# A change to a kernel

A Trainium2 kernel in raw Bass. Each change is traced through the code before it is run; then its result is given, and at the end why.

## The inputs

From the reference program:

~~~python
kernel_name = 'mk_adaln_ffn_d4_seqx_r8_746b77'
~~~

The reference program's inputs, by name, type and shape:

~~~text
x: float32 [64, 32, 512]
itok_B_8_3872: int32 [64]
itok_B_1_14: int32 [64]
itok_B_0_7: int32 [64]
itok_B_9_3973: int32 [64]
L0_cond_log_dt: float32 [32]
L0_cond_C: float32 [32, 64, 2]
L0_cond_log_A_real: float32 [32, 64]
L0_cond_A_imag: float32 [32, 64]
L0_cond_D: float32 [32]
L0_ffn_weight_fp8: float8_e4m3fn [512, 512]
L0_ffn_weight_scale: float32 [1]
L1_cond_weight: float32 [16, 512, 512]
L1_ffn_w1: float32 [1376, 512]
L1_ffn_w2: float32 [1376, 512]
L1_ffn_w3: float32 [512, 1376]
L2_cond_W: float32 [512, 512]
L2_cond_Wr: float32 [8, 512]
L2_cond_A: float32 [8, 16, 512]
L2_cond_B: float32 [8, 512, 16]
L2_ffn_Wq: float32 [64, 512]
L2_ffn_Wr: float32 [48, 64]
L2_ffn_aux_keys: float32 [128, 64]
L2_ffn_aux_values: float32 [128, 512]
L2_ffn_Wvd: float32 [32, 512]
L2_ffn_Wvu: float32 [512, 32]
L2_ffn_Wu1: float32 [128, 512]
L2_ffn_bu1: float32 [128]
L2_ffn_Wu2: float32 [1, 128]
L2_ffn_bu2: float32 [1]
L2_ffn_gate_w1: float32 []
L2_ffn_gate_bias: float32 []
L2_ffn_log_rel: float32 [128]
L3_cond_conv_w: float32 [1, 1, 5]
L3_ffn_W: float32 [512, 512]
L3_ffn_b: float32 [512]
L3_ffn_A: float32 [512, 32]
L3_ffn_Bmat: float32 [32, 512]
L3_ffn_LiMEs: float32 [8, 32]
~~~

## The kernel

This version passes the check below. Parts that the changes do not touch are left out, as marked.

~~~python
import numpy as np
import concourse.bass as bass
from concourse import mybir
from contextlib import ExitStack
f32 = mybir.dt.float32
f16 = mybir.dt.float16
bf16 = mybir.dt.bfloat16
i32 = mybir.dt.int32
u8 = mybir.dt.uint8
u16 = mybir.dt.uint16
ALU = mybir.AluOpType
ACT = mybir.ActivationFunctionType
AX = mybir.AxisListType
P = 128
NB, S, D = 64, 32, 512
TOK = NB * S
DC = D // P
TB = 4
TW = TOK // TB
NT = TW // P
TT = TOK // P
MODES = 64
# ... lines 23 to 27 left out
ADAPT = 16
GB = 4
GX = 3
GA = 3
NGR = (NB + ADAPT * (GB - 1)) // GB
HID = 1376
HCH = [min(P, HID - P * c) for c in range((HID + P - 1) // P)]
NH = len(HCH)
E, R = 8, 16
BOT, RDIM, NSLOT, VB = 64, 48, 128, 32
RANK = 32
BLK = 64
HALF = 1408
# ... lines 41 to 76 left out
def build(nc, A, out):
    ctx = ExitStack()
    with ctx:
        def sb(name, shape, dt=f32):
            return ctx.enter_context(nc.sbuf_tensor(name, shape, dt))
        ps = ctx.enter_context(nc.psum_tensor("ps", [P, 8, 512], f32))
        kpad = nc.dram_tensor("kpad", [S, KROW], f32, kind="Internal")
        xkeep = nc.dram_tensor("xkeep", [P, DC, TOK], f32, kind="Internal")
        X = sb("X", [P, DC, TOK])
        Yp = sb("Yp", [P, DC * TOK + GB * S])
        Up = sb("Up", [P, DC, TOK + (GB - 1) * S])
        yf = Yp[:, 0:DC * TOK]
# ... lines 89 to 91 left out
        T = sb("T", [P, 2, GH, D])
        tf = T[:, :, :, :].rearrange("p a b c -> p (a b c)")
        W1T = sb("W1T", [P, DC * HID])
        W2T = sb("W2T", [P, DC * HID])
        W3T = sb("W3T", [P, NH, D])
        w1f, w2f = W1T[:, :], W2T[:, :]
# ... lines 98 to 100 left out
        HL, HR = 64, HCH[-1] - 64
        wl0 = (NH - 1) * DC * P
        both = [wf[:, wl0 + o * 2 * HL:wl0 + (o + 1) * 2 * HL] for wf, o in ((w1f, 0), (w1f, 1), (w1f, 2), (w2f, 0))]
        rest = w2f[:, wl0 + 2 * HL:wl0 + 2 * HL + DC * 2 * HR].rearrange("p (k m h) -> p k m h", k=DC, m=2)
# ... lines 105 to 113 left out
        NTR = LC + 2 * LA
# ... lines 115 to 117 left out
        n0 = S * NTR
# ... lines 119 to 149 left out
        order = sb("order", [1, NB + ADAPT + 1 + NGR], i32)
# ... lines 151 to 182 left out
        lim = sb("lim", [E, RANK])
        limT = sb("limT", [RANK, E])
        lim4 = sb("lim4", [E, DC * RANK])
        cw = sb("cw", [P, 5])
        lc_i = sb("lc_i", [P, 1], i32)
        ilen = sb("ilen", [P, 2])
        sg = [yf[:, (DC * TOK // TW - 2 + i) * TW:(DC * TOK // TW - 1 + i) * TW] for i in range(2)]
        in_y = [yf[:, i * TW:(i + 1) * TW] for i in range(DC * TOK // TW - 2)]
        in_x = [X[:, i // TB, i % TB * TW:(i % TB + 1) * TW] for i in range(DC * TB)]
        in_t = [tf[:, i * TW:(i + 1) * TW] for i in range(4)]
# ... lines 193 to 199 stand in the diff
        slots, kept_x = {}, []
        for i, n in enumerate(UPS):
            if i >= T_FIRST:
                slots[n] = in_t.pop(0)
            elif n[0] == 0:
                slots[n] = in_y.pop(0)
            elif n[0] == 1 or n[0] == 2 and n[1] < DC * TB - NH:
                slots[n] = in_x.pop(0)
                kept_x.append(n)
            elif n[0] == 2 and n[1] < NH - 3:
                slots[n] = in_y.pop()
# ... lines 211 to 219 stand in the diff
            free[0] += n
            assert free[0] <= DC * TOK
            return uf[0:parts, a:a + n]
        def tiles(n, k, parts=P):
            return cut(n * k, parts).rearrange("p (t k) -> p t k", t=n)
        ha, hgx, qT, gu = cut(512), cut(512), cut(512, BOT + 1), cut(512)
# ... lines 226 to 234 left out
        vf = above[:, :, :].rearrange("p a b -> p (a b)").bitcast(f32)
        v2 = vf[:, 0:D]
        v2T = vf[:, D:2 * D].rearrange("p (c k) -> p c k", c=DC)
        rk = vf[0:RDIM, 2 * D:2 * D + NSLOT]
        wrn = vf[0:RDIM, 2 * D + NSLOT:2 * D + NSLOT + BOT]
        PR = w1f[:, 0:TT * NSLOT].rearrange("p (t k) -> p t k", t=TT)
# ... lines 241 to 247 stand in the diff
        diag = w2f[hi64, 2048:4096]
        sl, lg3, pr3, mk3, tp3, tm3 = (w2f[:, 4096 + 128 * i:4096 + 128 * i + k * 8].rearrange("p (t k) -> p t k", t=8)
                                       for i, k in enumerate([16, 8, 8, 8, 8, 8]))
        ss3 = w2f[:, 4864:4864 + 8 * 6].rearrange("p (a t) -> p a t", t=8)
        mx2, gm2 = w2f[:, 4928:4930], w2f[:, 4932:4934]
        gex = [w3f[(0 if i % 2 else YM):(YM if i % 2 else P), i // 2 * TW:(i // 2 + 1) * TW] for i in range(TB)]
# ... lines 254 to 256 left out
        yd = yf[hi64, 0:TOK]
        G = yf[:, TOK:2 * TOK]
        tmp = [yf[:, 2 * TOK + i * TW:2 * TOK + (i + 1) * TW] for i in range(2)]
        zq = yf[:, 0:TOK]
        results = [region[:, i * TW:(i + 1) * TW] for region, k in
                   ((w1f, 4), (tf, 4), (rawf, 4), (yf[:, 3 * TOK + 2 * TW:], 2), (vf, 2)) for i in range(k)]
        zg = yf[0:2 * E, 3 * TOK:3 * TOK + TOK // 2]
        var = sb("var", [P, TT, 2])
        lv = sb("lv", [P, TT])
        lvs = sb("lvs", [P, 2])
        lrn = sb("lrn", [P, TT])
# ... lines 268 to 274 stand in the diff
                p_prep a_v1 p_v2 p_lg d_gl a_ge d_gate p_ha a_ha p_gx d_hg p_c2 a_c2 g_xc
                p_tr d_st p_q a_q p_gup a_gu p_lr a_lr p_sc d_am a_pr a_lv p_lv a_sg d_un a_gt
                d_pn p_pt a_pt p_aux d_x3 p_za a_zt d_yd d_ys a_yg d_gex p_gb a_g d_zg p_sl d_mx g_mx d_lg3 a_e3 d_th a_mk
                d_w3 p_wt a_wt p_pm d_zp p_o d_o""".split():
            s[n] = ctx.enter_context(nc.semaphore(n))
        block = ctx.enter_context(nc.Block())
        UNITS = [(1, c) for c in range(NH)] + [(3, q) for q in range(4)]
        NU = len(UNITS)
        LEV = len(BOUNDS)
        PARTS = LEV * NU
# ... lines 285 to 290 left out
        QB = np.cumsum([0] + [2 if k == 1 else (NH + 3) // 4 for k, _ in UNITS]).tolist()
# ... lines 292 to 300 left out
        def normed(eng, u):
            if u == 0:
                eng.wait_ge(s["g_nrm"], 1)
            else:
                eng.wait_ge(s["d_nrm"], u)
        QBANK = [6 + i % 2 if i < QB[2] else 4 + i % 4 for i in range(QB[NU])]
# ... lines 307 to 326 left out
        def quant_dests(u):
            kind, c = UNITS[u]
            out_, n = [], QB[u]
            if kind == 1:
                h = HCH[c]
                for m, wf in enumerate((w1f, w2f)):
                    src = ps[:, QBANK[n + m], :].rearrange("p (c h) -> p c h", c=DC)
                    if c < NH - 1:
                        out_.append([(chunk(wf, c), src[:, :, 0:h])])
                    else:
                        three = w1f[:, wl0:wl0 + 6 * HL].rearrange("p (c m h) -> p c m h", c=3, m=2)
                        out_.append([(three[:, :, m, :], src[:, 0:3, 0:HL]),
                                     (both[3][:, m * HL:(m + 1) * HL], src[:, 3, 0:HL]),
                                     (rest[:, :, m, :], src[:, :, HL:h])])
                return out_
            g, q = c // 2, c % 2
            rows = slice(g * 2 * P + q, (g + 1) * 2 * P, 2)
            for m, c0 in enumerate(range(0, NH, 4)):
                k = min(4, NH - c0)
                whole = sum(HCH[c0 + i] == P for i in range(k))
                src = ps[:, QBANK[n + m], :].rearrange("p (c r) -> p c r", c=4)
                pairs = [(W3T[:, c0:c0 + whole, rows], src[:, 0:whole, :])]
                if whole < k:
                    r = HCH[c0 + k - 1]
# ... lines 351 to 358 stand in the diff
            return slice(tb * TW + t * P, tb * TW + (t + 1) * P)
        @block.sync
        def _(sp):
            halves = [slice(half * MODES, (half + 1) * MODES) for half in range(2)]
            sp.dma_start(sm[:, 0, :], A["log_dt"].partition_broadcast(P)).then_inc(s["l_s4"], 16)
            for r in halves:
                sp.dma_start(sm[r, 1, :], A["log_A_real"]).then_inc(s["l_s4"], 16)
                sp.dma_start(sm[r, 2, :], A["A_imag"]).then_inc(s["l_s4"], 16)
            sp.dma_start(cst[:, :], A["const"]).then_inc(s["l_cst"], 16)
            for r in halves:
                sp.dma_start(sm[r, 3, :], A["C_re"]).then_inc(s["l_s5"], 16)
                sp.dma_start(sm[r, 4, :], A["C_im"]).then_inc(s["l_s5"], 16)
            sp.dma_start(leni[:, 0, :], A["len0"].partition_broadcast(P)).then_inc(s["l_len"], 16)
            sp.dma_start(leni[:, 1, :], A["len3"].partition_broadcast(P)).then_inc(s["l_len"], 16)
            sp.dma_start(w0u, A["w0"].bitcast(u8).rearrange("(c p) o -> p c o", p=P)).then_inc(s["l_w0"], 16)
            sp.dma_start(wsc[:, :], A["w0scale"].partition_broadcast(P)).then_inc(s["l_w0"], 16)
            sp.wait_ge(s["g_dsk"], 1)
            for q in range(4):
                sp.dma_start(sm[q * 32:q * 32 + 1, 5, 0:HQ], A["Dskip"][q * HQ:(q + 1) * HQ].rearrange("(a h) -> a h", a=1)
                             ).then_inc(s["l_dsk"], 16)
            for c in range(DC):
                sp.dma_start(uc[:, c, :], A["xconv"][c]).then_inc(s["l_u"], 16)
            def load_unit(u):
                kind, c = UNITS[u]
                if u >= 2:
                    sp.wait_ge(s["m_ready"], 15 * (u - 1))
# ... lines 385 to 391 left out
                else:
                    g, q = c // 2, c % 2
                    o = q * (2 * HID - HALF)
                    for k in range(2):
                        cols = slice(k * HALF // 2, (k + 1) * HALF // 2)
# ... lines 397 to 399 left out
            sp.dma_start(X[:, :, :], A["xT"].rearrange("(c p) n -> p c n", p=P)).then_inc(s["l_x"], 16)
            kv = kpad.ap()
            sp.wait_ge(s["d_zp0"], 1)
            sp.dma_start(kv[:, 0:PAD], zpad).then_inc(s["l_kpz"], 16)
# ... lines 404 to 407 left out
            sp.wait_ge(s["l_kpz"], 16)
# ... lines 409 to 421 left out
            def keep(tb):
                sp.wait_ge(s["d_x1"], (tb + 1) * DC)
                sp.dma_start(xkeep.ap()[:, :, tok(tb)], X[:, :, tok(tb)]).then_inc(s["l_keep"], 16)
            def load_adapter(a):
                w = a % NWS
                if w == 2:
                    sp.dma_start(w3f[:, 2 * DC * D:2 * DC * D + (DC - 1) * D].rearrange("p (c o) -> p c o", c=DC - 1),
                                 A["wa"][a][0:(DC - 1) * P, :].rearrange("(c p) o -> p c o", p=P)).then_inc(s["l_wa2"], 16)
                    sp.dma_start(wb, A["wa"][a][(DC - 1) * P:, :]).then_inc(s["l_wa2"], 16)
# ... lines 431 to 458 left out
            for u in units_between(K_AD[-1 - NWS], PARTS):
                if u + 2 < NU:
                    load_unit(u + 2)
            sp.wait_ge(s["m_ready"], 15 * NU)
            for dst, name in ((l2a, "l2a"), (l2u, "wu1"), (l2q, "wq"), (wvd, "wvd")):
                sp.dma_start(dst, A[name].rearrange("(c p) o -> p c o", p=P)).then_inc(s["l_late"], 16)
            sp.dma_start(l2b, A["l2b"]).then_inc(s["l_late"], 16)
            sp.wait_ge(s["p_qt"], QB[NU])
            sp.wait_ge(s["p_gu"], TB * NH)
# ... lines 468 to 483 stand in the diff
            for oc in range(DC):
                sp.dma_start(zq[oc * RANK:(oc + 1) * RANK, :], zt[ZA:YM, :]).then_inc(s["l_zq"], 16)
            for n in range(TB * DC):
                tb, oc = n // DC, n % DC
                sp.wait_ge(s["d_o"], n + 1)
                sp.dma_start(out[oc * P:(oc + 1) * P, tok(tb)], results[n]).then_inc(s["l_out"], 16)
            sp.wait_ge(s["l_out"], 16 * TB * DC)
        @block.gpsimd
        def _(pool):
            nc.gpsimd.memset(sm[:, 5, :], 0.0).then_inc(s["g_dsk"], 1)
            nc.gpsimd.memset(kdk, 0.0).then_inc(s["g_dsk"], 1)
            pool.dma_start(idc_i[:, :], A["ids"].rearrange("(n a) -> n a", a=1)).then_inc(s["l_ids"], 16)
            pool.dma_start(idr_i[:, :], A["ids"].partition_broadcast(NB)).then_inc(s["l_ids"], 16)
            for dst, src in ((l2r[:, :, :], A["wr"].rearrange("(c p) o -> p c o", p=P)), (rq48[:, :], A["wrq"]),
# ... lines 498 to 508 left out
                pool.dma_start(dst, src).then_inc(s["l_sml"], 16)
            for q in range(4):
                src = A["lang"][q]
                pool.dma_start(lan_i[q * S:(q + 1) * S, :], src.partition_broadcast(S)).then_inc(s["l_sml"], 16)
            pool.wait_ge(s["l_dsk"], 64)
            pool.wait_ge(s["g_dsk"], 2)
            nc.gpsimd.tensor_copy(kdk[:, :, 0], sm[:, 5, 0:HQ]).then_inc(s["g_dsk"], 1)
            h, w = unit_shape(0)
            pool.wait_ge(s["d_rmx"], 1)
            r = raw[0:h, 0, 0:w].rearrange("p (n k) -> p n k", k=BLK)
            nc.gpsimd.tensor_tensor(r, r, rmax[0:h, 0:w // BLK].unsqueeze(2).to_broadcast([h, w // BLK, BLK]),
                                    ALU.mult).then_inc(s["g_nrm"], 1)
            pool.wait_ge(s["d_ord"], 1)
            g0 = GX + GA
            first = [pool.value_load(order[0:1, g0 + i:g0 + i + 1], min_val=0, max_val=NB - 1) for i in range(14)]
            pool.wait_ge(s["d_x1"], TB * DC)
            pool.sem_inc(s["g_xs"], g0 - GB + 1)
            for i, b in enumerate(first):
                pool.tensor_copy(Y[:, :, (g0 + i) * S:(g0 + i + 1) * S], X[:, :, bass.ds(b * S, S)]).then_inc(s["g_xs"], 1)
            with pool.Fori((g0 + 14) // 4, NB // 4) as t:
                bs = [pool.value_load(order[0:1, bass.ds(t * 4 + i, 1)], min_val=0, max_val=NB - 1) for i in range(4)]
                for i, b in enumerate(bs):
                    pool.tensor_copy(Y[:, :, bass.ds(t * (4 * S) + i * S, S)], X[:, :, bass.ds(b * S, S)]).then_inc(s["g_xs"], 1)
# ... lines 532 to 538 stand in the diff
                    for i, b in enumerate(bs):
# ... lines 540 to 546 stand in the diff
                pool.wait_ge(s["p_c2"], tb + 1)
                nc.gpsimd.tensor_tensor(X[:, :, tok(tb)], X[:, :, tok(tb)], Y[:, :, tok(tb)], ALU.add
                                        ).then_inc(s["g_xc"], 1)
            pool.wait_ge(s["d_mx"], 1)
            nc.gpsimd.partition_all_reduce(gm2, mx2, P, bass.bass_isa.ReduceOp.absmax).then_inc(s["g_mx"], 1)
        NSML = 16 * 20
        @block.scalar
        def _(act):
# ... lines 555 to 562 left out
            def level(m):
# ... lines 564 to 566 left out
                if m >= 2:
                    act.wait_ge(s["m_used"], m - 1)
                nc.scalar.activation(above[0:h, m % 2, 0:w], raw[0:h, u % 2, 0:w], ACT.Relu,
                                     scale=STEEP, bias=cst[0:h, C_BND + i:C_BND + i + 1]).then_inc(s["m_ready"], 1)
            def evac_quant(u):
                for m, pairs in enumerate(quant_dests(u)):
                    act.wait_ge(s["p_qt"], QB[u] + m + 1)
                    for dst, src in pairs:
                        last = nc.scalar.activation(dst, src, ACT.Copy)
                    last.then_inc(s["a_qt"], 1)
# ... lines 577 to 589 left out
            for i, b in enumerate(first):
                act.activation(Y[:, :, (GX + i) * S:(GX + i + 1) * S], X[:, :, bass.ds(b * S, S)], ACT.Copy
                               ).then_inc(s["a_xs"], 1)
            evac_quant(1)
            for a in range(ADAPT):
                for k in parts_of(K_AD, a, K_FFN0[-1]):
                    level(k)
                lo, hi = bounds[a:a + 2]
                with act.If(lo < hi), act.Fori(lo, hi) as g:
                    t = act.value_load(order[0:1, bass.ds(g + (NB + ADAPT + 1), 1)], min_val=0, max_val=NB - 1)
                    act.wait_ge(s["p_ad"], g + 2)
                    act.wait_ge(s["ad_out"], g + NG)
                    act.activation(Up[:, :, bass.ds(t * S, GB * S)],
                                   gslot[:, bass.ds(g % NG, 1), :, :].rearrange("p a c n -> p (a c) n"),
# ... lines 604 to 613 stand in the diff
                    level(k)
                act.wait_ge(s["p_gu"], n + 1)
                if n >= 2:
                    act.wait_ge(s["d_h"], n - 1)
                if c < NH - 1:
                    nc.scalar.activation(sg[n % 2][0:h, :], ps[0:h, n % 2, :], ACT.Silu).then_inc(s["a_silu"], 1)
                else:
                    if tb % 2 == 0:
                        nc.scalar.activation(sg[n % 2][0:2 * HR, :], ps[2 * HR:4 * HR, 2 + n % 2, :], ACT.Silu)
# ... lines 623 to 630 stand in the diff
            nc.scalar.activation(rk, ps[0:RDIM, 4, 0:NSLOT], ACT.Copy, scale=float(RDIM ** -0.5)).then_inc(s["a_rk"], 1)
            nc.scalar.activation(wrn, ps[0:RDIM, 4, NSLOT:NSLOT + BOT], ACT.Copy).then_inc(s["a_rk"], 1)
            act.wait_ge(s["p_w16"], 1)
            nc.scalar.activation(wz[:, :, E:2 * E], ps[:, 6, 0:DC * E].rearrange("p (c e) -> p c e", c=DC),
                                 ACT.Copy).then_inc(s["a_w16"], 1)
            act.wait_ge(s["p_v2"], 1)
            nc.scalar.activation(v2, ps[:, 7, :], ACT.Copy).then_inc(s["a_v2"], 1)
# ... lines 638 to 644 stand in the diff
                if tb:
                    act.wait_ge(s["p_lg"], tb)
                nc.scalar.activation(lgT, ps[:, 1, 0:P], ACT.Copy).then_inc(s["a_lgt"], 1)
            def rank_in(tb):
                act.wait_ge(s["p_ha"], tb + 1)
                if tb:
                    act.wait_ge(s["d_hg"], tb)
                nc.scalar.activation(ha, ps[:, 0, :], ACT.Copy).then_inc(s["a_ha"], 1)
# ... lines 653 to 656 left out
            act.wait_ge(s["p_va"], 1)
            nc.scalar.activation(va, ps[:, 3, 0:P], ACT.Copy).then_inc(s["a_va"], 1)
            for tb in range(TB):
# ... lines 660 to 662 left out
                nc.scalar.activation(Y[:, :, tok(tb)], ps[:, 4:8, :], ACT.Copy).then_inc(s["a_c2"], 1)
# ... lines 664 to 669 left out
                nc.scalar.activation(qT[0:BOT, TW // 2:], ps[BOT:, 1, 0:TW // 2], ACT.Copy).then_inc(s["a_q"], 1)
# ... lines 671 to 673 left out
                nc.scalar.activation(lrn[:, tb * NT:(tb + 1) * NT], ps[:, 5, 0:NT], ACT.Copy).then_inc(s["a_lr"], 1)
# ... lines 675 to 687 left out
            def turned(tb):
                act.wait_ge(s["p_pt"], tb + 1)
                nc.scalar.activation(PT[:, tok(tb)], ps[:, 4 + tb % 2, :], ACT.Copy).then_inc(s["a_pt"], 1)
            def slices(tb):
                act.wait_ge(s["p_za"], tb + 1)
                nc.scalar.activation(zt[:, tok(tb)], ps[0:YM, tb, :], ACT.Copy).then_inc(s["a_zt"], 1)
# ... lines 694 to 701 left out
            for tb in range(TB):
                act.wait_ge(s["p_gb"], tb + 1)
                nc.scalar.activation(G[:, tok(tb)], ps[:, tb % 2, :], ACT.Copy).then_inc(s["a_g"], 1)
# ... lines 705 to 708 left out
            for k in range(2):
                act.wait_ge(s["p_wt"], k + 1)
                nc.scalar.activation(wT[:, k * 512:(k + 1) * 512], ps[0:E, k, :], ACT.Copy).then_inc(s["a_wt"], 1)
        @block.tensor
        def _(pe):
            def mm(o, l, r, start, stop, **kw):
                return nc.tensor.matmul(o, l, r, start=start, stop=stop, **kw)
            pe.wait_ge(s["d_pp"], 1)
            pe.wait_ge(s["d_kz"], 1)
# ... lines 718 to 722 left out
            pe.wait_ge(s["l_cst"], 16)
# ... lines 724 to 726 left out
            mm(ps[0:1, 5, NB:NB + ADAPT + 1], ones[0:NB, 0:1], oneh[:, NB:], True, True).then_inc(s["p_ord"], 1)
            def turn_unit(u):
                kind, c = UNITS[u]
# ... lines 730 to 743 left out
                for m, group in enumerate(groups):
                    if free_bank(n + m):
                        pe.wait_ge(s["a_qt"], free_bank(n + m))
# ... lines 747 to 753 left out
            pe.wait_ge(s["l_u"], 16 * DC)
# ... lines 755 to 771 left out
            for n in range(TB * DC):
                tb, oc = n // DC, n % DC
# ... lines 774 to 787 left out
            for a in range(ADAPT):
                lo, hi = bounds[a:a + 2]
                pe.wait_ge(s[f"l_wa{a % NWS}"], WSINC[a % NWS] * (a // NWS + 1))
                with pe.If(lo < hi), pe.Fori(lo, hi) as g:
                    t = pe.value_load(order[0:1, bass.ds(g + (NB + ADAPT + 1), 1)], min_val=0, max_val=NB - 1)
                    pe.wait_ge(s["d_xs"], GX)
                    pe.wait_ge(s["a_xs"], GA)
                    pe.wait_ge(s["ad_out"], g + 1)
                    pe.wait_ge(s["g_xs"], t + 1)
# ... lines 797 to 804 left out
            pe.wait_ge(s["ad_out"], hi + NG)
            def up(n):
                tb, c = UPS[n]
                h = HCH[c]
                if tb == 0:
                    pe.wait_ge(s["a_qt"], QB[c + 1])
                if n >= 2:
                    pe.wait_ge(s["d_h"], n - 1)
                if c == NH - 1:
                    if tb % 2 == 0:
                        for k in range(DC):
                            for m in (1, 0):
                                for j in range(2):
                                    o = (2 * (1 - m) + j) * HR
                                    mm(ps[o:o + HR, 2 + n % 2, :], rest[:, k, m, :], Up[:, k, tok(tb + j)], k == 0, k == DC - 1)
                    for k in range(DC):
                        last = mm(ps[:, n % 2, :], both[k], Up[:, k, tok(tb)], k == 0, k == DC - 1)
                    last.then_inc(s["p_gu"], 1)
                    return
                for wf, bk in ((w1f, n % 2), (w2f, 2 + n % 2)):
# ... lines 825 to 852 stand in the diff
            def prepare_values():
                pe.wait_ge(s["a_v1"], 1)
                mm(ps[:, 7, :], v1, wvu, True, True)
                for c in range(DC):
                    last = mm(ps[:, 5, c * NSLOT:(c + 1) * NSLOT], wvu[:, c * P:(c + 1) * P], v1, True, True)
                last.then_inc(s["p_v2"], 1)
                pe.wait_ge(s["a_rk"], 2)
                mm(ps[0:BOT, 4, 256:256 + NSLOT], wrn, rk, True, True).then_inc(s["p_rke"], 1)
            for n in range(TB * NH):
                up(n)
# ... lines 863 to 874 stand in the diff
                    pe.wait_ge(s["a_q"], tb - 1)
                for c in range(DC):
                    for t in range(NT):
                        last = mm(ps[32 * t:32 * t + E, 1, 0:P], l2r[:, c, :], X[:, c, tile(tb, t)], c == 0, c == DC - 1)
                last.then_inc(s["p_lgt"], 1)
            def rank_in(tb):
                for c in range(DC):
                    last = mm(ps[:, 0, :], l2a[:, c, :], X[:, c, tok(tb)], c == 0, c == DC - 1)
                last.then_inc(s["p_ha"], 1)
            def turn_logits(tb):
                pe.wait_ge(s["a_lgt"], tb + 1)
# ... lines 886 to 897 left out
            for tb in range(TB):
                for oc in range(DC):
                    if tb:
                        if oc == 0:
                            pe.wait_ge(s["a_gu"], tb)
                        if oc == 1:
                            pe.wait_ge(s["a_lr"], tb)
                        if oc == 2:
                            pe.wait_ge(s["d_am"], tb)
                    else:
                        pe.wait_ge(s["a_kk"], 1)
                        pe.wait_ge(s["a_w16"], 1)
                        pe.wait_ge(s["a_v2"], 2)
                    for c in range(DC):
# ... lines 912 to 917 stand in the diff
                    last.then_inc(s["p_va"], 1)
                pe.wait_ge(s["d_gate"], tb + 1)
                if tb:
                    pe.wait_ge(s["d_st"], NT * tb)
                for t in range(NT):
# ... lines 923 to 940 left out
                pe.wait_ge(s["a_lgt"], min(tb + 2, TB))
# ... lines 942 to 950 left out
                for t in range(NT):
                    if t == 0:
                        pe.wait_ge(s["d_st"], NT * tb) if tb else pe.wait_ge(s["a_va"], 1)
# ... lines 954 to 961 left out
                pe.wait_ge(s["d_ak"], 1)
# ... lines 963 to 971 left out
            def slices_aux(tb):
                pe.wait_ge(s["a_pt"], tb + 1)
                mm(ps[:, tb, :], va, PT[:, tok(tb)], False, True).then_inc(s["p_za"], 1)
# ... lines 975 to 984 left out
            mm(ps[:, 5, 8:9], ones[:, :], lvs[:, 0:1], True, True).then_inc(s["p_lv"], 1)
# ... lines 986 to 992 left out
            def aux(n):
                tb, oc = n // DC, n % DC
                if n >= 4:
                    pe.wait_ge(s["d_x3"], n - 3)
                mm(ps[:, BANKS_AUX[n % 4], :], v2[:, oc * P:(oc + 1) * P], PT[:, tok(tb)], True, True).then_inc(s["p_aux"], 1)
            for n in range(2 * DC):
                aux(n)
            pe.wait_ge(s["l_l3w"], 16)
            def base(n):
                tb, oc = n // DC, n % DC
# ... lines 1003 to 1006 left out
                elif n < 6:
                    pe.wait_ge(s["d_x3"], TB * DC - 4 + BANKS_AUX.index(BANKS3[n]) + 1)
# ... lines 1009 to 1014 left out
            def spread_gates(tb):
# ... lines 1016 to 1021 left out
                for k, half in ((0, slice(YM, P)), (1, slice(0, YM))):
                    mm(ps[:, k, :], ones[half, :], gex[tb + k], True, True).then_inc(s["p_gb"], 1)
# ... lines 1024 to 1028 left out
            def lift(n):
                tb, oc = n // DC, n % DC
                pe.wait_ge(s["d_zp"], tb + 1)
                g = slice(oc * RANK, (oc + 1) * RANK)
                mm(ps[:, BANKS3[n % 8], :], bm4[g, :], zq[g, tok(tb)], False, True).then_inc(s["p_o"], 1)
# ... lines 1034 to 1065 left out
        def _(dve):
# ... lines 1067 to 1149 left out
            lo, hi = slice(0, MODES), slice(MODES, P)
# ... lines 1151 to 1193 left out
            def level(m):
# ... lines 1195 to 1204 left out
                dve.wait_ge(s["m_ready"], m + 1)
                src = above[0:h, m % 2, 0:w]
                if i == 0:
                    V.tensor_scalar(ac, src, float(STEPS[0]), float(NF4[0]), ALU.min, ALU.add
                                    ).then_inc(s["m_used"], 1)
                else:
                    V.scalar_tensor_tensor(out=ac, in0=src, scalar=float(STEPS[i]), in1=ac,
                                           op0=ALU.min, op1=ALU.add).then_inc(s["m_used"], 1)
                dve.wait_ge(s["m_used"], m + 1)
# ... lines 1214 to 1226 left out
            dve.wait_ge(s["l_w0"], 32)
# ... lines 1228 to 1242 left out
            step = 1
# ... lines 1244 to 1254 left out
            V.tensor_copy(order[:, NB:], gord[:, :]).then_inc(s["d_ord"], 1)
            dve.wait_ge(s["l_len"], 32)
# ... lines 1257 to 1263 left out
            dve.wait_ge(s["l_x"], 16)
            for n in range(TB * DC):
                tb, oc = n // DC, n % DC
# ... lines 1267 to 1271 left out
                V.scalar_tensor_tensor(out=X[:, oc, tok(tb)], in0=ps[:, BANKS0[n % len(BANKS0)], :], scalar=wsc[:, 0:1],
                                       in1=X[:, oc, tok(tb)], op0=ALU.mult, op1=ALU.add).then_inc(s["d_x1"], 1)
            dve.wait_ge(s["d_x1"], TB * DC)
            for i, b in enumerate(first):
                dve.tensor_copy(Y[:, :, i * S:(i + 1) * S], X[:, :, bass.ds(b * S, S)]).then_inc(s["d_xs"], 1)
# ... lines 1277 to 1282 left out
            def hidden(n):
                h = HCH[UPS[n][1]]
                dve.wait_ge(s["a_silu"], n + 1)
                if n == T_FIRST:
                    dve.wait_ge(s["p_qt"], QB[NU - 1])
                if n == X_FIRST:
                    dve.wait_ge(s["l_keep"], 16 * TB)
                    dve.wait_ge(s["a_xs"], GA)
                    dve.wait_ge(s["g_xs"], NB - GB + 1)
                tb, c = UPS[n]
                if c < NH - 1:
                    V.tensor_tensor(slots[UPS[n]][0:h, :], sg[n % 2][0:h, :], ps[0:h, 2 + n % 2, :], ALU.mult
                                    ).then_inc(s["d_h"], 1)
# ... lines 1296 to 1300 left out
                V.tensor_tensor(slots[tb, c][0:HL, :], sg[n % 2][HL:2 * HL, :], ps[HL:2 * HL, n % 2, :], ALU.mult
                                ).then_inc(s["d_h"], 1)
            for n in range(TB * NH):
# ... lines 1304 to 1306 left out
            dve.wait_ge(s["l_sml"], NSML)
            link(V.tensor_copy(lan[:, :], lan_i[:, :]))
            tt(lbias[:, :, :], cst[:, C_IOTA:C_IOTA + E].unsqueeze(1).to_broadcast([P, TT, E]),
               lan[:, :].unsqueeze(2).to_broadcast([P, TT, E]), ALU.is_equal)
            ts(lbias[:, :, :], lbias[:, :, :], 5.0, None, ALU.mult, ALU.bypass)
# ... lines 1312 to 1334 stand in the diff
            link(V.memset(qT[BOT:BOT + 1, :], 1.0))
            dve.wait_ge(s["p_prep"], 1)
            V.tensor_scalar(akT[0:BOT, :], akT[0:BOT, :], float(BOT ** -0.5), None, ALU.mult).then_inc(s["d_ak"], 1)
            def gates(tb):
                dve.wait_ge(s["p_lg"], tb + 1)
# ... lines 1340 to 1358 left out
            V.tensor_copy(wz[:, :, YM:], mnat[:, :, :]).then_inc(s["d_wz"], 1)
            dve.wait_ge(s["l_l3w"], 16)
            V.tensor_copy(wz[:, :, 0:E], l3w[:, :, 0:E]).then_inc(s["d_wz"], 1)
            for tb in range(TB):
# ... lines 1363 to 1387 left out
                V.tensor_reduce(nmx, am, AX.X, ALU.max, negate=True).then_inc(s["d_am"], 1)
# ... lines 1389 to 1432 left out
            for tb in range(TB):
                V.tensor_tensor(gex[tb].rearrange("p (b s) -> p b s", s=S),
                                diag[:, tok(tb)].rearrange("p (b s) -> p b s", s=S),
                                ysm[:, 2:3, 0:S].to_broadcast([NB, TW // S, S]), ALU.mult).then_inc(s["d_gex"], 1)
# ... lines 1437 to 1442 left out
            src = ps[:, 0, 0:8 * 2 * E].rearrange("p (t k) -> p t k", t=8)
# ... lines 1444 to 1476 left out
            for n in range(TB * DC):
                tb, oc = n // DC, n % DC
# ... lines 1479 to 1482 left out
def kernel(**inputs):
# ... lines 1484 to 1514 left out
    arrays, A = {}, {}
    for name, a in lay.items():
        a = _np.ascontiguousarray(a)
        arrays[f"in_{name}"] = a
        A[name] = nc.dram_tensor(f"in_{name}", a.shape, _mybir.dt.from_np(a.dtype), kind="ExternalInput").ap()
# ... lines 1520 to 1523 left out
~~~

## The check

Each version is built for the chip and then run in the instruction-level simulator with its race detector on. The run must end, and the outputs must be finite and agree with the reference within bounds. A version can fail by a data race, a semaphore race, a deadlock, NaN or inf, wrong values, a read of memory that it has not written, or a refusal by the build. The simulator fills memory that was never written with NaN and refuses most reads of bytes that still belong to an earlier tile. The race detector takes semaphore waits and drains, with what follows from them, as order. Queue order serves between TensorE's matmuls and transposes, except in the row-tile case below; on another engine it does not order a compute instruction's write after an earlier compute instruction's read, whatever the distance. It also counts as data races, when nothing orders them, two engines on one PSUM bank and 32-partition quadrant, reads included; two matmuls from different row tiles of one tiling mode into one bank and quadrant; and two Pool instructions in which different Q7 cores both read or both write the same 16 partitions, the cores being counted from each operand's start partition. A wait on an engine's compute instruction covers its earlier compute instructions. Most reads of SBUF or PSUM bytes last written under another tensor's name are refused, padding included.

## Change 1, to the kernel above

~~~diff
--- before.py
+++ after.py
@@ -193,7 +193,6 @@
         UPS = ([(tb, c) for c in range(NH - 3) for tb in range(TB - 1)] +
                [(tb, c) for c in range(NH - 3, NH) for tb in range(TB - 2)] +
                [(TB - 2, c) for c in range(NH - 3, NH)] + [(TB - 1, NH - 1)] + [(TB - 1, c) for c in range(NH - 1)])
-        DOWNS = [(tb, c) for tb in range(TB) for c in range(NH)]
         in_u = [Up[:, i % DC, i // DC * TW:(i // DC + 1) * TW] for i in range((TB - 1) * DC)]
         U_FIRST = [1 + max(UPS.index((tb, c)) for c in range(NH)) for tb in range(TB - 1)]
         T_FIRST = TB * NH - 2
@@ -211,9 +210,36 @@
             else:
                 assert i >= U_FIRST[((TB - 1) * DC - len(in_u)) // DC]
                 slots[n] = in_u.pop(0)
-        fo = [yf[:, i * DC * TW:(i + 1) * DC * TW].rearrange("p (c n) -> p c n", c=DC) for i in range(3)]
+        NP, KH, OH = TB // 2, (NH - 1) // 2, DC // 2
+        PRODUCTS = [(kind, o) for kind in "1263754" for o in range(OH)]
+        NPROD = len(PRODUCTS)
+        H = slots
+        T1 = [w1f[:, (KH + k) * TW:(KH + k + 1) * TW] for k in range(KH)]
+        T2 = [w1f[:, k * TW:(k + 1) * TW] for k in range(KH)]
+        S1, S2 = (w2f[:, 4 * TW + i * KH * OH * P:4 * TW + (i + 1) * KH * OH * P].rearrange("p (k o) -> p k o", k=KH) for i in range(2))
+        S4a = w2f[:, 4608:4608 + (KH - 2) * OH * P].rearrange("p (k o) -> p k o", k=KH - 2)
+        S4b = tf[:, 3 * TW:3 * TW + 2 * OH * P].rearrange("p (k o) -> p k o", k=2)
+        S4 = [S4a[:, k, :] for k in range(KH - 2)] + [S4b[:, k, :] for k in range(2)]
+        lo_o, hi_o = slice(0, OH * P), slice(OH * P, DC * P)
+        A11, A12 = W3T[:, 0:KH, lo_o], W3T[:, KH:2 * KH, lo_o]
+        A21, A22 = W3T[:, 0:KH, hi_o], W3T[:, KH:2 * KH, hi_o]
+        BANK1 = {"1": 4, "2": 6, "6": 2, "3": 0, "7": 4, "c": 6, "5": 2, "4": 2}
+        u1 = sg
+        fo = [yf[:, 0:DC * TW].rearrange("p (c n) -> p c n", c=DC), Up[:, :, (TB - 1) * TW:TB * TW],
+              yf[:, 4 * TW:8 * TW].rearrange("p (c n) -> p c n", c=DC),
+              w1f[:, 0:DC * TW].rearrange("p (c n) -> p c n", c=DC)]
+        MIX, MIX_N = {}, 0
+        for name, k in ([("S1", 1), ("S2", 1), (("T1", 0), KH), (("T2", 0), KH), ("S4", 2), (("C11", 0, 0), 1), (("C11", 0, 1), 1),
+                         (("T4", 0), KH), ("S3", 1), (("T3", 0), KH)] +
+                        [((n, 0, o), 1) for n in ("U1", "U2") for o in range(OH)] +
+                        [((n, 0, o), 1) for o in range(OH) for n in ("U3", "V2", "C22", "C12")] +
+                        [((n, 1), KH) for n in ("T1", "T2", "T3")] + [(("C21", 0, 0), 1), (("C21", 0, 1), 1)] +
+                        [(("C11", 1, 0), 1), (("C11", 1, 1), 1), (("T4", 1), KH)] +
+                        [((n, 1, o), 1) for n in ("U1", "U2") for o in range(OH)] +
+                        [((n, 1, o), 1) for o in range(OH) for n in ("U3", "V2", "C22", "C12")]):
+            MIX_N += k
+            MIX[name] = MIX_N
         X_FIRST = min(UPS.index(n) for n in kept_x)
-        X_LAST = max(DOWNS.index(n) for n in kept_x)
         free = [0]
         def cut(n, parts=P):
             a = free[0]
@@ -241,7 +267,7 @@
         PT = w1f[:, 2048:4096]
         SL, ZA, YM = 0, RANK, 2 * RANK
         wz = w1f[:, 4096:4096 + DC * P].rearrange("p (c k) -> p c k", c=DC)
-        aT = w1f[0:RANK, 4608:5120]
+        aT = tf[0:RANK, 2 * TW:3 * TW]
         va = w1f[:, 5120:5120 + P]
         zt = w2f[0:YM, 0:TOK]
         hi64 = slice(YM, P)
@@ -268,7 +294,7 @@
         den = sb("den", [P, TT])
         gq = sb("gq", [P, 6, TT])
         s = {}
-        for n in """l_zq g_xs a_xs d_nrm m_ready m_used g_nrm d_xs p_w16 a_rk a_v2 p_rke a_kk g_pad d_wz p_va a_va p_lgt a_lgt l_l3 a_w16 d_w16 d_ak d_rmx a_fo g_x2 l_cst l_s4 l_s5 l_w0 l_u l_x l_len l_ids l_kpz l_kp0 l_kp1 l_kp2 l_kp3 l_dsk g_dsk d_kz l_keep l_back l_strip0 l_strip1 l_strip2 l_strip3 l_strip4 l_raw0 l_raw1 l_wa0 l_wa1 l_wa2 l_wa3 l_late l_prep l_l3w
+        for n in """l_zq g_xs a_xs d_nrm m_ready m_used g_nrm d_xs p_w16 a_rk a_v2 p_rke a_kk g_pad d_wz p_va a_va p_lgt a_lgt l_l3 a_w16 d_w16 d_ak d_rmx g_x2 l_cst l_s4 l_s5 l_w0 l_u l_x l_len l_ids l_kpz l_kp0 l_kp1 l_kp2 l_kp3 l_dsk g_dsk d_kz l_keep l_back l_strip0 l_strip1 l_strip2 l_strip3 l_strip4 l_raw0 l_raw1 l_wa0 l_wa1 l_wa2 l_wa3 l_late l_prep l_l3w p_c10 d_mix a_out1
                 l_sml l_diag l_bm l_out d_sl
                 v_step d_ones d_zp0 d_ang a_ang d_pp p_k d_k d_w0 p_conv d_conv p_ffn0 d_x1
                 d_oneh p_ord d_ord p_ad ad_out  d_dq p_qt a_qt p_gu a_silu d_h p_down d_x2
@@ -351,8 +377,10 @@
                     pairs.append((W3T[0:r, c0 + k - 1, rows], src[0:r, k - 1, :]))
                 out_.append(pairs)
             return out_
-        def down_bank(tb):
-            return 4 - 4 * (tb % 2)
+        def done_step(p, kind, o):
+            return NPROD * p + PRODUCTS.index((kind, o)) + 1
+        def out_done(name, p, o):
+            return 2 * OH * p + OH * ["M1", "C10"].index(name) + o + 1
         def tok(tb):
             return slice(tb * TW, (tb + 1) * TW)
         def tile(tb, t):
@@ -468,16 +496,18 @@
             sp.dma_start(l2w, A["l2w"].rearrange("(c p) o -> p c o", p=P)).then_inc(s["l_late"], 16)
             sp.dma_start(avT, A["avT"].rearrange("(c p) o -> p c o", p=P)).then_inc(s["l_prep"], 16)
             sp.dma_start(wvu, A["wvu"]).then_inc(s["l_prep"], 16)
-            sp.wait_ge(s["p_down"], X_LAST + 1)
+            sp.dma_start(aT, A["l3aT"]).then_inc(s["l_prep"], 16)
+            sp.wait_ge(s["p_down"], done_step(1, "1", OH - 1))
+            sp.wait_ge(s["d_mix"], MIX["T1", 1])
             sp.wait_ge(s["l_keep"], 16 * TB)
             for tb in range(TB):
                 sp.dma_start(X[:, :, tok(tb)], xkeep.ap()[:, :, tok(tb)]).then_inc(s["l_back"], 16)
-            sp.dma_start(aT, A["l3aT"]).then_inc(s["l_l3"], 16)
+            sp.wait_ge(s["p_down"], done_step(1, "5", OH - 1))
             sp.dma_start(wz[:, :, ZA:YM], A["l3a"].rearrange("(c p) o -> p c o", p=P)).then_inc(s["l_l3"], 16)
             sp.dma_start(diag, A["diag"]).then_inc(s["l_diag"], 16)
             for oc in range(DC):
                 sp.dma_start(bm4[oc * RANK:(oc + 1) * RANK, :], A["bmat"][:, oc * P:(oc + 1) * P]).then_inc(s["l_bm"], 16)
-            sp.wait_ge(s["p_down"], TB * NH)
+            sp.wait_ge(s["p_down"], NP * NPROD)
             sp.dma_start(l3w, A["l3w"].rearrange("(c p) o -> p c o", p=P)).then_inc(s["l_l3w"], 16)
             sp.wait_ge(s["a_zt"], TB)
             sp.wait_ge(s["d_ys"], 1)
@@ -532,7 +562,7 @@
             nc.gpsimd.memset(Yp[:, DC * TOK:], 0.0).then_inc(s["g_xs"], GB)
             pool.wait_ge(s["l_back"], 16 * TB)
             for tb in range(TB - 2):
-                pool.wait_ge(s["a_fo"], tb + 1)
+                pool.wait_ge(s["d_mix"], MIX["C21" if tb == 0 else "C12", 0, OH - 1])
                 with pool.Fori(0, TW // S // 4) as t:
                     bs = [pool.value_load(order[0:1, bass.ds(t * 4 + (tb * (TW // S) + i), 1)], min_val=0, max_val=NB - 1)
                           for i in range(4)]
@@ -540,7 +570,7 @@
                         pool.tensor_tensor(X[:, :, bass.ds(b * S, S)], X[:, :, bass.ds(b * S, S)],
                                            fo[tb][:, :, bass.ds(t * (4 * S) + i * S, S)], ALU.add
                                            ).then_inc(s["g_x2"], 1)
-            pool.wait_ge(s["p_down"], TB * NH)
+            pool.wait_ge(s["p_down"], done_step(1, "5", OH - 1))
             nc.gpsimd.memset(wz[:, :, 2 * E:ZA], 0.0).then_inc(s["g_pad"], 1)
             for tb in range(TB):
                 pool.wait_ge(s["a_c2"], tb + 1)
@@ -604,10 +634,17 @@
                                    ACT.Copy).then_inc(s["ad_out"], 1)
                 for u in turns_ad(a):
                     evac_quant(u)
-            def layer1_out(tb):
-                act.wait_ge(s["p_down"], (tb + 1) * NH)
-                b0 = down_bank(tb)
-                nc.scalar.activation(fo[tb], ps[:, b0:b0 + 4, :], ACT.Copy).then_inc(s["a_fo"], 1)
+            def layer1_out(p):
+                for o in range(OH):
+                    act.wait_ge(s["p_down"], done_step(p, "1", o))
+                    if p:
+                        act.wait_ge(s["d_mix"], MIX["U3", p - 1, o])
+                    nc.scalar.activation(u1[o], ps[:, BANK1["1"] + o, :], ACT.Copy).then_inc(s["a_out1"], 1)
+                for o in range(OH):
+                    act.wait_ge(s["p_c10"], OH * p + o + 1)
+                    if p:
+                        act.wait_ge(s["d_mix"], MIX["T4", p])
+                    nc.scalar.activation(fo[2 * p + 1][:, OH + o, :], ps[:, BANK1["c"] + o, :], ACT.Copy).then_inc(s["a_out1"], 1)
             for n, (tb, c) in enumerate(UPS):
                 h = HCH[c]
                 for k in parts_of(K_UP, n, AD_LAST):
@@ -623,8 +660,9 @@
                     nc.scalar.activation(sg[n % 2][HL:2 * HL, :], ps[0:HL, n % 2, :], ACT.Silu).then_inc(s["a_silu"], 1)
                 for u in turns_up(n):
                     evac_quant(u)
-            for tb in range(TB - 1):
-                layer1_out(tb)
+            act.wait_ge(s["d_h"], TB * NH)
+            for p in range(NP):
+                layer1_out(p)
             act.wait_ge(s["p_prep"], 1)
             act.wait_ge(s["m_used"], 15 * NU)
             nc.scalar.activation(v1, ps[0:VB, 5, 0:NSLOT], ACT.Copy).then_inc(s["a_v1"], 1)
@@ -638,7 +676,7 @@
             nc.scalar.activation(v2T, ps[:, 5, :].rearrange("p (c k) -> p c k", c=DC), ACT.Copy).then_inc(s["a_v2"], 1)
             act.wait_ge(s["p_rke"], 1)
             nc.scalar.activation(kk[0:BOT, 0:NSLOT], ps[0:BOT, 4, 256:256 + NSLOT], ACT.Copy).then_inc(s["a_kk"], 1)
-            act.wait_ge(s["d_x2"], NB // 2)
+            act.wait_ge(s["d_x2"], NB)
             act.wait_ge(s["g_x2"], NB // 2)
             def logits(tb):
                 act.wait_ge(s["p_lgt"], tb + 1)
@@ -825,28 +863,62 @@
                     for k in range(DC):
                         last = mm(ps[0:h, bk, :], chunk(wf, c)[:, k, :], Up[:, k, tok(tb)], k == 0, k == DC - 1)
                 last.then_inc(s["p_gu"], 1)
-            def down(n):
-                tb, c = DOWNS[n]
-                h = HCH[c]
-                pe.wait_ge(s["d_h"], UPS.index((tb, c)) + 1)
-                if c == 0 and tb >= 2:
-                    pe.wait_ge(s["a_fo"], tb - 1)
-                if c == 0 and tb == 1:
-                    pe.wait_ge(s["d_h"], TB * NH)
-                for oc in range(DC):
-                    last = mm(ps[:, down_bank(tb) + oc, :], W3T[0:h, c, oc * P:(oc + 1) * P], slots[tb, c][0:h, :], c == 0, c == NH - 1)
+            def step(p, kind, o):
+                lo, hi = 2 * p, 2 * p + 1
+                oc, oh = slice(o * P, (o + 1) * P), slice((OH + o) * P, (OH + o + 1) * P)
+                rest = None
+                if kind == "1":
+                    if p:
+                        pe.wait_ge(s["d_mix"], MIX["U2", p - 1, o])
+                    pe.wait_ge(s["d_h"], 1 + max(UPS.index((lo, c)) for c in range(NH)))
+                    terms = [(A11[:, k, oc], H[lo, k]) for k in range(KH)]
+                elif kind == "2":
+                    if p:
+                        pe.wait_ge(s["a_out1"], out_done("C10", p - 1, o))
+                    terms = [(A12[:, k, oc], H[lo, KH + k]) for k in range(KH)]
+                    rest = (oc, lo)
+                elif kind == "6":
+                    if p:
+                        pe.wait_ge(s["d_mix"], MIX["C21", p - 1, o])
+                    pe.wait_ge(s["d_mix"], MIX["T2", p])
+                    terms = [(S2[:, k, oc], T2[k]) for k in range(KH)]
+                elif kind == "3":
+                    pe.wait_ge(s["d_mix"], MIX["C12", p - 1, o] if p else MIX["S4"])
+                    pe.wait_ge(s["d_h"], 1 + max(UPS.index((hi, c)) for c in range(NH)))
+                    terms = [(S4[k][:, oc], H[hi, KH + k]) for k in range(KH)]
+                    rest = (oc, hi)
+                elif kind == "7":
+                    pe.wait_ge(s["d_mix"], MIX["C11", p, o])
+                    mm(ps[:, BANK1["c"] + o, :], W3T[0:HCH[-1], NH - 1, oh], H[hi, NH - 1][0:HCH[-1], :], True, True
+                       ).then_inc(s["p_c10"], 1)
+                    pe.wait_ge(s["a_out1"], out_done("M1", p, o))
+                    pe.wait_ge(s["d_mix"], MIX["T3", p])
+                    terms = [(A21[:, k, oc], H[hi, k]) for k in range(KH)]
+                elif kind == "5":
+                    pe.wait_ge(s["d_mix"], MIX["U1", p, o])
+                    terms = [(S1[:, k, oc], T1[k]) for k in range(KH)]
+                else:
+                    pe.wait_ge(s["d_mix"], MIX["C22", p, o])
+                    terms = [(A22[:, k, oc], H[lo, KH + k]) for k in range(KH)]
+                    rest = (oh, lo)
+                b = BANK1[kind] + o
+                for k, (l, r) in enumerate(terms):
+                    last = mm(ps[:, b, :], l, r, k == 0, rest is None and k == KH - 1)
+                if rest:
+                    cols, tb = rest
+                    last = mm(ps[:, b, :], W3T[0:HCH[-1], NH - 1, cols], H[tb, NH - 1][0:HCH[-1], :], False, True)
                 last.then_inc(s["p_down"], 1)
             def prepare():
                 pe.wait_ge(s["l_sml"], NSML)
-                pe.wait_ge(s["l_prep"], 32)
+                pe.wait_ge(s["l_prep"], 48)
                 pe.wait_ge(s["l_late"], 16 * 6)
-                pe.wait_ge(s["a_fo"], TB - 1)
+                pe.wait_ge(s["a_out1"], out_done("C10", NP - 1, OH - 1))
+                pe.wait_ge(s["d_mix"], MIX["U2", NP - 1, OH - 1])
                 mm(ps[0:RDIM, 4, 0:NSLOT], rq48[:, :], akT[0:BOT, :], True, True)
                 nc.tensor.transpose(ps[0:RDIM, 4, NSLOT:NSLOT + BOT], rq48[:, :], ident[0:BOT, 0:BOT])
                 for c in range(DC):
                     last = mm(ps[0:VB, 5, 0:NSLOT], wvd[:, c, :], avT[:, c, :], c == 0, c == DC - 1)
                 last.then_inc(s["p_prep"], 1)
-                pe.wait_ge(s["l_l3"], 32)
                 for c in range(DC):
                     last = mm(ps[:, 6, c * E:(c + 1) * E], aT[:, c * P:(c + 1) * P], limT[:, :], True, True)
                 last.then_inc(s["p_w16"], 1)
@@ -863,12 +935,13 @@
                 for u in turns_up(n):
                     turn_unit(u)
             pe.wait_ge(s["a_qt"], QB[NU])
-            for n in range(TB * NH):
-                down(n)
-                if n == (TB - 1) * NH + 3:
-                    prepare()
+            for p in range(NP):
+                for kind, o in PRODUCTS:
+                    step(p, kind, o)
+                    if done_step(p, kind, o) == NP * NPROD - 1:
+                        prepare()
             prepare_values()
-            pe.wait_ge(s["d_x2"], NB // 2)
+            pe.wait_ge(s["d_x2"], NB)
             pe.wait_ge(s["g_x2"], NB // 2)
             def logits(tb):
                 if tb >= 2:
@@ -912,6 +985,7 @@
                         mm(ps[:, 4 + oc, :], l2w[:, c, oc * P:(oc + 1) * P], X[:, c, tok(tb)], c == 0, False)
                 if tb == 0:
                     pe.wait_ge(s["d_wz"], 2)
+                    pe.wait_ge(s["l_l3"], 16)
                     pe.wait_ge(s["g_pad"], 1)
                     for c in range(DC):
                         last = mm(ps[:, 3, 0:P], v2T[:, c, :], wz[:, c, :], c == 0, c == DC - 1)
@@ -1312,23 +1386,93 @@
             link(V.tensor_copy(ilen[hi64, 0:1], lc_i[hi64, :]))
             link(V.reciprocal(ilen[hi64, 1:2], ilen[hi64, 0:1]))
             link(V.tensor_copy(lim4[:, :].rearrange("p (a r) -> p a r", a=DC), lim[:, :].unsqueeze(1).to_broadcast([E, DC, RANK])))
+            NS2 = TW // S
+            places = [[dve.value_load(order[0:1, tb * NS2 + i:tb * NS2 + i + 1], min_val=0, max_val=NB - 1) for i in range(NS2)]
+                      for tb in (TB - 2, TB - 1)]
+            def add_back(tb, ocs, src):
+                for i, b in enumerate(places[tb - (TB - 2)]):
+                    dve.tensor_tensor(X[:, ocs, bass.ds(b * S, S)], X[:, ocs, bass.ds(b * S, S)],
+                                      src[:, :, i * S:(i + 1) * S], ALU.add).then_inc(s["d_x2"], 1)
+            def mix(o, a, b, op):
+                V.tensor_tensor(o, a, b, op).then_inc(s["d_mix"], 1)
+            def sums1(p):
+                lo, hi = 2 * p, 2 * p + 1
+                if p:
+                    dve.wait_ge(s["p_down"], done_step(p - 1, "5", OH - 1))
+                for k in range(KH):
+                    mix(T1[k], H[hi, k], H[lo, k], ALU.subtract)
+                dve.wait_ge(s["d_mix"], MIX["T1", p])
+                for k in range(KH):
+                    mix(T2[k], H[hi, KH + k], T1[k], ALU.subtract)
+            def sums3(p):
+                for k in range(KH):
+                    mix(H[2 * p + 1, k], H[2 * p + 1, KH + k], H[2 * p + 1, k], ALU.subtract)
+            def sums4(p):
+                dve.wait_ge(s["p_down"], done_step(p, "2", OH - 1))
+                for k in range(KH):
+                    mix(H[2 * p, KH + k], H[2 * p, KH + k], T2[k], ALU.subtract)
+            def read(kind, o):
+                return ps[:, BANK1[kind] + o, :]
+            def first_sums(p):
+                for o in range(OH):
+                    dve.wait_ge(s["a_out1"], out_done("M1", p, o))
+                    dve.wait_ge(s["p_down"], done_step(p, "2", o))
+                    mix(fo[2 * p][:, o, :], u1[o], read("2", o), ALU.add)
+            def middle_sums(p):
+                for o in range(OH):
+                    dve.wait_ge(s["p_down"], done_step(p, "6", o))
+                    dve.wait_ge(s["d_mix"], MIX["C11", p, o])
+                    mix(u1[o], u1[o], read("6", o), ALU.add)
+                for o in range(OH):
+                    dve.wait_ge(s["p_down"], done_step(p, "7", o))
+                    dve.wait_ge(s["d_mix"], MIX["U1", p, o])
+                    mix(fo[2 * p][:, OH + o, :], u1[o], read("7", o), ALU.add)
+            def last_sums(p, o):
+                c12, c22 = fo[2 * p + 1][:, o, :], fo[2 * p + 1][:, OH + o, :]
+                dve.wait_ge(s["p_down"], done_step(p, "5", o))
+                dve.wait_ge(s["a_out1"], out_done("C10", p, o))
+                dve.wait_ge(s["d_mix"], MIX["U2", p, o])
+                mix(c12, u1[o], read("5", o), ALU.add)
+                mix(c22, c22, fo[2 * p][:, OH + o, :], ALU.add)
+                dve.wait_ge(s["d_mix"], MIX["V2", p, o])
+                mix(c22, c22, read("5", o), ALU.add)
+                mix(c12, c12, read("3", o), ALU.add)
+            dve.wait_ge(s["d_h"], TB * NH)
+            dve.wait_ge(s["a_qt"], QB[NU])
+            dve.wait_ge(s["p_gu"], TB * NH)
+            mix(S1, A21, A22, ALU.add)
+            dve.wait_ge(s["d_mix"], MIX["S1"])
+            mix(S2, S1, A11, ALU.subtract)
+            sums1(0)
+            mix(S4a, A12[:, 0:KH - 2, :], S2[:, 0:KH - 2, :], ALU.subtract)
+            mix(S4b, A12[:, KH - 2:, :], S2[:, KH - 2:, :], ALU.subtract)
+            first_sums(0)
+            sums4(0)
+            mix(A21, A11, A21, ALU.subtract)
+            sums3(0)
+            middle_sums(0)
+            for o in range(OH):
+                last_sums(0, o)
+            sums1(1)
+            sums3(1)
+            for o in range(OH):
+                dve.wait_ge(s["p_down"], done_step(0, "4", o))
+                mix(fo[0][:, OH + o, :], fo[0][:, OH + o, :], read("4", o), ALU.add)
+            first_sums(1)
+            sums4(1)
+            middle_sums(1)
+            last_sums(1, 0)
+            last_sums(1, 1)
+            dve.wait_ge(s["d_mix"], MIX_N)
             dve.wait_ge(s["l_back"], 16 * TB)
-            n0 = (TB - 2) * (TW // S)
-            dve.wait_ge(s["a_fo"], TB - 1)
-            with dve.Fori(0, TW // S // 4) as t:
-                bs = [dve.value_load(order[0:1, bass.ds(t * 4 + (n0 + i), 1)], min_val=0, max_val=NB - 1) for i in range(4)]
-                for i, b in enumerate(bs):
-                    dve.tensor_tensor(X[:, :, bass.ds(b * S, S)], X[:, :, bass.ds(b * S, S)],
-                                      fo[2][:, :, bass.ds(t * (4 * S) + i * S, S)], ALU.add).then_inc(s["d_x2"], 1)
-            n0 += TW // S
-            last = [dve.value_load(order[0:1, n0 + i:n0 + i + 1], min_val=0, max_val=NB - 1) for i in range(TW // S)]
-            dve.wait_ge(s["p_down"], TB * NH)
-            b0 = down_bank(TB - 1)
-            for i, b in enumerate(last):
-                dve.tensor_tensor(X[:, :, bass.ds(b * S, S)], X[:, :, bass.ds(b * S, S)],
-                                  ps[:, b0:b0 + 4, i * S:(i + 1) * S], ALU.add).then_inc(s["d_x2"], 1)
+            add_back(TB - 2, slice(0, DC), fo[2])
+            add_back(TB - 1, slice(0, DC), fo[3])
+            dve.wait_ge(s["d_x2"], NB // 2)
+            for o in range(OH):
+                dve.wait_ge(s["p_down"], done_step(1, "4", o))
+                add_back(TB - 2, slice(OH + o, OH + o + 1), ps[:, BANK1["4"] + o:BANK1["4"] + o + 1, :])
             dve.wait_ge(s["g_x2"], NB // 2)
-            dve.wait_ge(s["d_x2"], NB // 2)
+            dve.wait_ge(s["d_x2"], NB)
             for i in range(SENT):
                 link(V.memset(repl[:, :, 2 + i:3 + i], -1e30 * (i + 1)))
                 link(V.memset(vals[:, :, E + i:E + i + 1], -1e30 * (i + 1)))
~~~

### Trace

1. The hunks in diff order.
   - Constants: DOWNS goes. NP=2, KH=5, OH=2, a 14-entry PRODUCTS list, T1/T2 in w1f, S1/S2/S4a in w2f, S4b in tf, BANK1, `u1 = sg`, four `fo`, MIX counts.
   - aT moves from w1f to tf[2TW:3TW]. Semaphores: a_fo out; p_c10, d_mix, a_out1 in.
   - sync: aT is loaded on l_prep, and the X reload, wz, diag and l3w get new p_down waits.
   - Pool: adds wait d_mix; the wz memset waits on product 5.
   - ACT: new `layer1_out`, wait d_x2 64.
   - PE: `step` replaces `down`, prepare moves, l_prep 48, l_l3 16.
   - DVE: the mixes, then `add_back`.

2. Placement of H. NH=11, last chunk 96 rows. H[0,c] is yf tile c. H[1,*] and H[2,0..4] fill X. H[2,5..7] are yf 13, 12, 11. H[2,8..10], H[3,10] and H[3,0..7] are the 12 in_u tiles, Up blocks 0 to 2. H[3,8] and H[3,9] are tf tiles 0 and 1. sg is yf 14 and 15. Chunks 0 to 9 are full 128 rows, so no half-filled tile enters a mix.

3. Ranges. T2 is w1f 0:2560 and T1 is 2560:5120, of 5504. S1 is w2f 2048:3328, S2 3328:4608, S4a 4608:5376, of 5504. S4b is tf 1536:2048, clear of aT (1024:1536). All are disjoint while live.

4. Algebra. T1=B12-B11, T2=B22-T1, T3=B22-B12, and T4 is stored as B21-T2, the negated form. C21 therefore adds product 4. U1=P1+P6, U2=U1+P7, C12=U1+P5+P3, C22=U2+P5 plus the chunk-10 product. The 96-row remainders go with product 2 (C11), 3 (C12), 4 (C21) and "c" (C22), each once. The values agree with the full product.

5. MIX counts. DVE order gives S1=1, S2=2, T1=7, T2=12, S4=14, C11=15,16, T4=21, S3=22, T3=27, U1=28,29, U2=30,31, then U3,V2,C22,C12 per o up to 39. Second pass: T1=44, T2=49, T3=54, C21=55,56, C11=57,58, T4=63, U1=64,65, U2=66,67, end 75. `sums1(1)`, `sums3(1)`, the C21 loop and `first_sums(1)` follow that order exactly.

6. PSUM banks. Products 1 and 7 share 4,5: 7 waits `out_done("M1", p, o)`, and 1 of pass 1 waits U2. Products 2 and c share 6,7: c waits C11, and 2 of pass 1 waits C10. Products 6, 5, 4 share 2,3: 5 waits U1, 4 waits C22 (the last reader of 5), and 6 of pass 1 waits C21. Product 3 on 0,1 waits S4, which follows `dve.wait_ge(s["d_h"], TB * NH)`; in pass 1 it waits C12. Prepare uses 4, 5, 6 after C10 and U2 of pass 1, while DVE may read only 0 to 3. No bank pair remains open.

7. Could `fo` overwrite a live H? C11(0) writes yf 0,1 after product 2, hence after product 1 in PE order; the DVE reads by T1(0) are covered by the wait for 7. C11(1) and U2(1) write yf 4 to 7, where H[0,5..7] feed product 4 of pass 0; the wait on product 2 of pass 1 comes after it. ACT writes fo[3] tiles 2,3 over T2 after p_c10 (behind product 6) and after MIX["T4",1]. U3(1) over T2[0..1] is behind U2(1) and product 5. fo[1] in Up block 3 has no H and is written after every gate matmul finished.

8. In-place writes. T3 overwrites H[hi,k] after T1 was waited. T4 waits product 2. S3 overwrites A21, last read by the S1 mix, which was waited; product 7 reads it behind T3. T1(1) waits product 5 of pass 0. T2(1) overwrites values read by T4(0); the waits on V2(0) cover those reads, and product 6 is covered by later p_down.

9. Is T2 read too early in `sums4(0)`? T2[0] is increment 8 and its reader is 17, with no d_mix wait of 12 or more between; product 2 does not depend on T2 either. Pass 1 is alike: 45 and 59. This is a DVE read after a DVE write at distance nine. The stated queue-order exclusion at any distance names a write after an earlier read. The Trainium skill's VectorE page says a consecutive pair without a semaphore can read stale data, and that one intervening DVE op removed the effect. That is a measurement, not a guarantee, so some doubt stays.

10. X and later loads. The X reload waits product 1 of pass 1 and MIX["T1",1]=44, so H[2,0..4] and all of H[1,*] are finished with. wz (w1f 4096:4608) covers T1[3]; product 5 of pass 1 is done and itself waited U1(1), beyond T2(1). The diag load lies over S1 and S2, both finished then. l_prep has three DMAs, 48. l_l3 has one, 16, waited before the wz matmul.

11. Progress. Pass 0: products 1 and 2 need d_h only; 6 needs T2; 3 needs S4; c needs C11; 7 needs M1 and T3; 5 needs U1; 4 needs C22, whose C10 copy depends only on p_c10. In pass 1, product 6 waits C21(0), which waits product 4 of pass 0. ACT's M1(1) waits U3(0). Prepare after step 27 waits U2(1)=67, reachable from product 7. No cycle appears.

12. Adding back. DVE increments d_x2 16+16, waits 32, then adds banks 2 and 3 for 16+16 more: 64=NB, as every waiter expects. Pool's fo[0] and fo[1] reads start at 56 and 39. Each PSUM add has one PSUM tensor input, and Pool gets none. 32 loaded values are now live on DVE; the Trainium skill does not say the register limit.

13. Unseen: where kk, avT, l2w and wvu lie. ACT writes kk before its g_x2 wait, and if kk were in Up it could meet Pool's fo[1] reads. The printed lines do not show this.

14. Weighing: no certain fault was found. The riskiest printed access is `sums4` reading T2, held by distance alone; next come the register count and the unseen placements. The write-after-read places are closed by explicit waits, such as `dve.wait_ge(s["d_mix"], MIX["T1", p])`. The forecast is a pass, with a data race as the main alternative.

Verdict before the run: it passes the check (chance of passing: 72 in 100).

### Result

The version failed with a data race.

~~~text
RaceCondition: Single-core race (core 0)
READ(W1T) without proper synchronization with prior op WRITE(W1T) which is DVE instruction #541, but this READ is only synchronized with DVE instructions through #540.
Prior Instruction I-8277 : DVE TensorTensor wait:S[d_mix]>=7 out=[dt.float32@W1T_set:[[5504, 128], [1, 512]]] in=[dt.float32@X_set+5120:[[8192, 128], [1, 512]], dt.float32@W1T_set+2560:[[5504, 128], [1, 512]]] op=AluOpType.subtract  update:S[d_mix]++1
Current Instruction I-8291 : DVE TensorTensor wait:S[p_down]>=4 out=[dt.float32@Yp_set+2560:[[8320, 128], [1, 512]]] in=[dt.float32@Yp_set+2560:[[8320, 128], [1, 512]], dt.float32@W1T_set:[[5504, 128], [1, 512]]] op=AluOpType.subtract  update:S[d_mix]++1
~~~

## Trying a fix

Step 9 found this: #541 is `T2[0]`, d_mix increment 8, and the reader is T4's first subtraction, increment 17. DVE is known complete only through #540, `T1[4]`. A d_mix wait for `MIX["T2", p]` in `sums4` cures both passes.

~~~diff
--- before.py
+++ after.py
@@ -1410,4 +1410,5 @@
             def sums4(p):
                 dve.wait_ge(s["p_down"], done_step(p, "2", OH - 1))
+                dve.wait_ge(s["d_mix"], MIX["T2", p])
                 for k in range(KH):
                     mix(H[2 * p, KH + k], H[2 * p, KH + k], T2[k], ALU.subtract)
~~~

The waits become 12 and 49, both for increments that DVE issued earlier, so they cover all five T2 tiles and cannot deadlock. No count changes. The other printed mixes that read a mixed tile or overwrite a read one have a d_mix wait behind them. What remains is a fault the first one hid, in the left-out placements or in the 32 loaded values; a pass is more likely. Chance of passing: 82 in 100.

The patched version passed the check.

The run confirms that the wait clears the reported race, and the check reports no second fault; the patched version was not run on a chip. The patch cures the fault and takes back no part of the change: the first T4 mix now waits until all five T2 writes have finished. Pass 1 was mended by the same line, but no run tested that half alone. The printed code shows no other place to mend.

## Why change 1 failed

The rule comes from the stated check: among compute instructions queue order serves only between TensorE's matmuls and transposes, except in the row-tile case, so a DVE read of an earlier DVE result needs a wait or a drain, or what follows from one. Before the change there were no chained mixes: DVE wrote each hidden tile once and TensorE read it behind a `d_h` wait.

On a chip the skill page reports that one intervening DVE op removed the staleness it measured. Eight mixes stand between here, so harm is unlikely, though those cases are not this one and AWS's compiler also demands a semaphore.

The trace in hindsight. Step 9 found the exact pair and rightly saw that product 2 does not depend on T2. It then set the hole aside: "The stated queue-order exclusion at any distance names a write after an earlier read." That took a read after a write at distance nine as possibly ordered. The check lists waits and drains as order and, among compute instructions, grants queue order only to TensorE's matmuls and transposes, so nothing supported the assumption. The chip measurement about one intervening op was allowed to weigh on a checker verdict.

Step 14 repeated it: "no certain fault was found", with the access "held by distance alone". Distance is no line that closes a race. The diff's own practice was a sign: `sums1` waits for `MIX["T1", p]` before reading T1, and `last_sums` waits for V2 before reusing c22, while the failing `sums4` has no such wait.

To carry over. When a change adds chains of DVE mixes, find for each read of an earlier DVE result what orders it: a semaphore wait whose value reaches that write's increment, a drain, or a wait on another engine from which that write's completion follows. Under this check, several intervening DVE instructions do not replace it.
